# A change to a kernel

A Trainium2 kernel in raw Bass for eight cores. Each change is traced through the code before it is run; then its result is given, and at the end why.

## The inputs

The reference program's inputs, by name, type and shape, before any split over the cores:

~~~text
L0_attn_x: float32 [2, 2048, 256]
L0_attn_wq: float32 [256, 256]
L0_attn_bq: float32 [256]
L0_attn_wu: float32 [256, 256]
L0_attn_bu: float32 [256]
L0_ffn_ln_gamma: float32 [256]
L0_ffn_ln_beta: float32 [256]
L0_ffn_fc1_q: int32 [256, 1024]
L0_ffn_fc1_scales: float32 [2, 1024]
L0_ffn_fc1_bias: float32 [1024]
L0_ffn_fc2_q: int32 [1024, 256]
L0_ffn_fc2_scales: float32 [8, 256]
L0_ffn_fc2_bias: float32 [256]
~~~

## The kernel

This version passes the check below. Parts that the changes do not touch are left out, as marked.

~~~python
from contextlib import ExitStack
import numpy as np
import concourse.bass as bass
import concourse.mybir as mybir
F32 = mybir.dt.float32
F32R = mybir.dt.float32r
I32 = mybir.dt.int32
ALU = mybir.AluOpType
ACT = mybir.ActivationFunctionType
AX = mybir.AxisListType
NCORES = 8
P = 128
EMB = 256
HD = 16
CH = EMB // HD
ROWS = 512
GROUPS = ROWS // P
EH = EMB // P
PLACES = CH // EH
F = 1024
FC = F // P
EPS = 1e-5
SCALE = float(EMB) ** -0.5
# ... lines 24 to 27 left out
QT = 512
QS = P * CH // QT
VW = 32
K_ROWS = 4 * HD
COPIES = P // K_ROWS
LATER = GROUPS - 1
# ... lines 34 to 75 stand in the diff
        return nc.dram_tensor(name, shape, dt, kind=kind).ap()
    n_columns = 5 * EH + FC + FC * EH + EH * FC
    x_rows = dram("x_rows", [GROUPS, P, EMB])
    x_cols = dram("x_cols", [EH, P, ROWS])
    wq_t = dram("wq_t", [P, EH, EMB])
    wu_t = dram("wu_t", [P, EH, EMB])
    fc1_q = dram("fc1_q", [P, EH * F], I32)
    fc2_q = dram("fc2_q", [P, FC * EMB], I32)
    columns = dram("columns", [P, n_columns])
    bq_row = dram("bq_row", [1, EMB])
    out_cols = dram("out_cols", [EH, P, ROWS], kind="ExternalOutput")
    with ExitStack() as ctx:
        def sb(name, shape, dt=F32):
            return ctx.enter_context(nc.sbuf_tensor(name, shape, dt))
        def sem(name):
            return ctx.enter_context(nc.semaphore(name))
        with ExitStack() as early:
# ... lines 93 to 106 stand in the diff
        keys = sb("keys", [P, GROUPS, CH, P], F32R)
        queries = sb("queries", [P, GROUPS, PLACES, P], F32R)
        values = sb("values", [P, GROUPS, CH, VW])
        x_in = sb("x_in", [P, GROUPS, EMB])
        xT = sb("xT", [P, EH, ROWS])
        xn = sb("xn", [P, GROUPS, EMB])
        hn = sb("hn", [P, GROUPS, EMB])
        xnT = sb("xnT", [P, EH, ROWS])
# ... lines 115 to 117 left out
        wq_sb = sb("wq_sb", [P, EH, EMB])
        wu_sb = sb("wu_sb", [P, EH, EMB])
        w1_hi = sb("w1_hi", [P, EH * F], F32R)
        w2_hi = sb("w2_hi", [P, FC * EMB], F32R)
        cols = sb("cols", [P, n_columns])
# ... lines 123 to 128 stand in the diff
        b2_half = sb("b2_half", [P, EH])
        s2_quarter = sb("s2_quarter", [P, EH, FC])
        ident = sb("ident", [P, P])
# ... lines 132 to 139 left out
        length2 = sb("length2", [P, GROUPS, CH])
# ... lines 141 to 145 left out
        excess_top = sb("excess_top", [P, 1])
        excess_all = sb("excess_all", [1, 1])
        wide = sb("wide", [1, 1], I32)
# ... lines 149 to 168 left out
        bq_c, bu_c, gamma_c, beta_c, b2_c = (column(EH) for _ in range(5))
# ... lines 170 to 172 left out
        scores_ps = ctx.enter_context(nc.psum_tensor("scores", [P, SCORE_SLOTS * 2 * QT], F32))
        accs_ps = ctx.enter_context(nc.psum_tensor("accs", [P, 2 * QT], F32))
        score_ps = [scores_ps[:, i * 2 * QT:(i + 1) * 2 * QT] for i in range(SCORE_SLOTS)]
        acc_ps = [accs_ps[:, 0:QT], accs_ps[:, QT:2 * QT]]
        bank = [scores_ps[:, i * QT:(i + 1) * QT] for i in range(2 * SCORE_SLOTS)]
# ... lines 178 to 188 left out
        xn_ready = [sem("xn_first_ready"), sem("xn_rest_ready")]
        hn_ready = sem("hn_ready")
        x0_turned = sem("x0_turned")
        xnT_ready = [sem("xnT_first_ready"), sem("xnT_rest_ready")]
# ... lines 193 to 201 left out
        queries0_ready = sem("queries0_ready")
        keys0_ready = sem("keys0_ready")
        q_cols_ready = sem("q_cols_ready")
        q_hi_ready = sem("q_hi_ready")
        q_lo_ready = sem("q_lo_ready")
        stacked = [None] + [sem(f"stacked{g}") for g in range(1, GROUPS)]
        q_sq_ready = sem("q_sq_ready")
        values_ready = sem("values_ready")
        length2_ready = sem("length2_ready")
        own_top_ready = sem("own_top_ready")
        own_diag_ready = sem("own_diag_ready")
        tops_in_psum = sem("tops_in_psum")
        head_top_ready = sem("head_top_ready")
        shift_ready = sem("shift_ready")
# ... lines 216 to 222 left out
        side_in_psum = sem("side_in_psum")
        side_free = sem("side_free")
# ... lines 225 to 231 left out
        exp_u_ready = sem("exp_u_ready")
        gate_den_ready = sem("gate_den_ready")
# ... lines 234 to 239 stand in the diff
        pv_done = sem("pv_done")
        acc_turned = sem("acc_turned")
# ... lines 242 to 244 left out
        s_in_psum = sem("s_in_psum")
# ... lines 246 to 254 left out
        block = ctx.enter_context(nc.Block())
        PARTS = [slice(0, 1), slice(1, GROUPS)]
        def rows_of(g):
# ... lines 258 to 264 stand in the diff
            return again * GROUPS + g
        def shift_rows(g):
            return (y_hi if g < 2 else y_lo)[0:2, (g % 2) * FC // 2:(g % 2 + 1) * FC // 2, :]\
                .rearrange("r f n -> r (f n)").rearrange("r (c b n) -> r b c n", b=COPIES, n=P)
        STACKS = 2 * COPIES * 4
        def s_place(g, h):
# ... lines 271 to 277 stand in the diff
            sp.dma_start(wq_sb[:, :, :], wq_t).then_inc(wq_loaded, 16)
            sp.dma_start(bq_sb[:, :], bq_row).then_inc(bq_loaded, 16)
# ... lines 280 to 282 left out
            sp.dma_start(w1_int[:, :], fc1_q).then_inc(w_loaded[0], 16)
            sp.dma_start(w2_int[:, :], fc2_q).then_inc(w_loaded[1], 16)
            sp.dma_start(wu_sb[:, :, :], wu_t).then_inc(late_loaded, 16)
            sp.dma_start(xT[:, :, :], x_cols.rearrange("h p n -> p h n")).then_inc(late_loaded, 16)
            def stack(g, part, key_place, query_place):
                flat = part[:, g - 1, :, :].bitcast(F32)
                for copy in range(COPIES):
                    for place in key_place:
                        start = copy * K_ROWS + place * HD
                        sp.dma_start(keys[start:start + HD, g, :, :].bitcast(F32)
                                     .rearrange("d (c h) n -> d c (h n)", h=EH),
                                     flat.rearrange("p h n -> p (h n)")).then_inc(stacked[g], 16)
                    for place in query_place:
                        start = copy * K_ROWS + place * HD
                        sp.dma_start(queries[start:start + HD, g, :, :].bitcast(F32), flat[:, copy, :])\
                            .then_inc(stacked[g], 16)
# ... lines 299 to 407 left out
        def _(act):
# ... lines 409 to 411 left out
            act.activation(xnT[:, :, rows_of(0)], x0_ps.rearrange("p (h n) -> p h n", h=EH), ACT.Copy)\
                .then_inc(xnT_ready[0], 1)
            act.wait_ge(q0_hi_ready, 1)
            act.activation(key_rows[:, :, :, 0, :], q0_hi[:, :, :].bitcast(F32).unsqueeze(2)
                           .to_broadcast([P, CH, 2 * COPIES, HD]), ACT.Copy).then_inc(key_hi_spread, 1)
            act.wait_ge(q0_lo_ready, 1)
            act.activation(query_rows[:, :, 1, :, :], q0_lo[:, :, :].bitcast(F32).unsqueeze(2)
                           .to_broadcast([P, CH, 2, HD]), ACT.Copy).then_inc(query_lo_spread, 1)
            for i in range(2):
                act.wait_ge(query_bank_turned, i + 1)
                act.activation(queries[:, 0, i * 4:(i + 1) * 4, :].rearrange("p c n -> p (c n)"), query_bank[i], ACT.Copy)\
                    .then_inc(queries0_ready, 1)
            def tanh(again, f):
                n = again * FC + f
                act.wait_ge(side_free, side_count(again, FC1 + EH * f + EH - 1))
                if n >= 2:
                    act.wait_ge(y_ready, n - 1)
                act.activation(y_tanh[f % 2], y_pre[:, f % 3, :], ACT.Tanh, scale=0.5).then_inc(y_tanh_ready, 1)
# ... lines 430 to 452 stand in the diff
            with act.If(is_wide):
                for f in range(FC):
# ... lines 455 to 462 stand in the diff
                count = 0
                def link(ins):
# ... lines 465 to 467 left out
                each = range(groups.start, groups.stop)
# ... lines 469 to 504 left out
            def save_values(g, source):
                return dve.tensor_copy(values[:, g, :, 0:HD].rearrange("p (c h) d -> p h c d", h=EH),
                                       source.rearrange("p (h d c) -> p h c d", h=EH, d=HD))
            def lengths(g):
                dve.wait_ge(q_sq_ready, g + 1)
                dve.tensor_reduce(length2[:, g, :], q_sq[:, g, :].rearrange("p (c d) -> p c d", d=HD), AX.X, ALU.add)\
                    .then_inc(length2_ready, 1)
            def own_tops(first, last):
                dve.wait_ge(length2_ready, last)
                dve.tensor_reduce(own_top[:, first:last], length2[:, first:last, :], AX.X, ALU.max).then_inc(own_top_ready, 1)
                dve.wait_ge(own_top_ready, min(first, 1) + 1)
                for g in range(first, last):
                    dve.tensor_scalar(own_diag[:, max(g - 1, 0), :], ident[:, :], own_top[:, g:g + 1], None, ALU.mult)\
                        .then_inc(own_diag_ready, 1)
            def head_shifts(first, last, source):
                dve.tensor_reduce(head_top[:, first:last], source.rearrange("p (g n) -> p g n", n=P), AX.X, ALU.max)\
                    .then_inc(head_top_ready, 1)
                dve.wait_ge(head_top_ready, min(first, 1) + 1)
                dve.tensor_scalar(shift[:, first:last], head_top[:, first:last], -SCALE, None, ALU.mult)\
                    .then_inc(shift_ready, 1)
# ... lines 525 to 538 left out
            dve.tensor_copy(key_rows[:, :, :, 1, :], q0_lo[:, :, :].bitcast(F32).unsqueeze(2)
                            .to_broadcast([P, CH, 2 * COPIES, HD])).then_inc(key_lo_spread, 1)
# ... lines 541 to 543 left out
            def save_keys0(i):
                dve.wait_ge(key_bank_turned, i + 1)
                dve.tensor_copy(keys[:, 0, i * 4:(i + 1) * 4, :].rearrange("p c n -> p (c n)"), key_bank[i])\
                    .then_inc(keys0_ready, 1)
            save_keys0(0)
            dve.wait_ge(tops_in_psum, 1)
            head_shifts(0, 1, top0_ps)
            for i in range(1, 4):
                save_keys0(i)
            for _ in rest:
                pass
# ... lines 555 to 557 left out
                .then_inc(halves_ready, 1)
            for n in range(2):
# ... lines 560 to 566 stand in the diff
                dve.tensor_scalar(hT[:, h, :], bank_of(0, n), gamma_c[:, h:h + 1], beta_c[:, h:h + 1],
                                  ALU.mult, ALU.add).then_inc(side_free, 1)
            def fc1_sum(again, f, k):
                n, m = FC1 + EH * f + k, again * FC + f
                dve.wait_ge(side_in_psum, side_count(again, n))
                pre = y_pre[:, f % 3, :]
                if k == 0:
                    if m >= 3:
                        dve.wait_ge(y_ready, m - 2)
                    dve.tensor_scalar(pre, bank_of(again, n), s1_c[:, f, 0:1], b1_c[:, f:f + 1], ALU.mult, ALU.add)\
                        .then_inc(side_free, 1)
                else:
                    dve.wait_ge(side_free, side_count(again, n - 1))
                    dve.scalar_tensor_tensor(out=pre, in0=bank_of(again, n), scalar=s1_c[:, f, 1:2], in1=pre,
                                             op0=ALU.mult, op1=ALU.add).then_inc(side_free, 1)
            def hidden(again, f):
                m = again * FC + f
                dve.wait_ge(y_tanh_ready, m + 1)
                if m >= 2:
                    dve.wait_ge(y_lo_ready, m - 1)
                dve.scalar_tensor_tensor(out=y[f % 2], in0=y_tanh[f % 2], scalar=1.0, in1=y_pre[:, f % 3, :],
                                         op0=ALU.add, op1=ALU.mult).then_inc(y_ready, 1)
            def seed_u(again):
                dve.wait_ge(halves_ready, 2)
                dve.wait_ge(xnT_ready[0], 1)
                dve.wait_ge(xnT_ready[1], EH)
                for h in range(EH):
                    dve.tensor_scalar(u[:, h, :], xnT[:, h, :], b2_half[:, h:h + 1], None, ALU.add).then_inc(u_seeded, 1)
            def add_z(again, h, f):
                n = FC2 + FC * h + f
                dve.wait_ge(side_in_psum, side_count(again, n))
                if f == 0:
                    dve.wait_ge(u_seeded, EH * (again + 1))
                else:
                    dve.wait_ge(side_free, side_count(again, n - 1))
                dve.scalar_tensor_tensor(out=u[:, h, :], in0=bank_of(again, n), scalar=s2_quarter[:, h, f:f + 1],
                                         in1=u[:, h, :], op0=ALU.mult, op1=ALU.add).then_inc(side_free, 1)
            def clamp_u(again, h):
                dve.wait_ge(side_free, side_count(again, FC2 + FC * (h + 1) - 1))
                dve.tensor_scalar(gate_den[:, h, :], u[:, h, :], LARGEST_EXP, -LARGEST_EXP, ALU.min, ALU.max)\
                    .then_inc(clamped_ready, 1)
            def gate_reciprocal(again, h, g):
                dve.wait_ge(gate_den_ready, again * EH + h + 1)
                dve.reciprocal(gate[:, h, rows_of(g)], gate_den[:, h, rows_of(g)]).then_inc(gate_rec_ready, 1)
            def normalise(again, g):
# ... lines 612 to 638 left out
            def save_s(again, g):
# ... lines 640 to 647 left out
                for h in range(EH):
                    dve.wait_ge(s_in_psum, EH * n + h + 1)
                    s_part, bias = s_place(g, h), bu_c[:, h:h + 1]
                    if g < GROUPS - 1:
                        dve.tensor_scalar(s_cols[:, g, h, :], s_part, bias, None, ALU.add).then_inc(s_saved, 1)
                    else:
                        dve.scalar_tensor_tensor(out=s_cols[:, g, h, :], in0=s_part, scalar=bias, in1=gate[:, h, rows_of(g)],
                                                 op0=ALU.add, op1=ALU.mult).then_inc(s_saved, 1)
# ... lines 656 to 660 left out
            def excesses(part):
                if part < 2:
                    dve.wait_ge(w_hi_ready, part + 1)
                    dve.tensor_reduce(w_top[:, part:part + 1], (w1_hi, w2_hi)[part][:, :].bitcast(F32), AX.X, ALU.max,
                                      apply_absolute_value=True).then_inc(excess_ready, 1)
                    return
                dve.wait_ge(length2_ready, GROUPS)
                dve.tensor_reduce(excess_top[:, :], length2[:, :, :], AX.XY, ALU.max).then_inc(excess_ready, 1)
                dve.wait_ge(excess_ready, 3)
                dve.tensor_scalar(excess[:, 0:2], w_top[:, :], 1.0 / EXACT_INTEGER, None, ALU.mult).then_inc(excess_ready, 1)
                dve.tensor_scalar(excess[:, 2:3], excess_top[:, :], SCALE / BOUND_LIMIT, None, ALU.mult)\
# ... lines 672 to 748 stand in the diff
            with dve.If(is_wide):
                def rest_of_weights(n):
                    dve.wait_ge(w_loaded[n], 32)
                    dve.scalar_tensor_tensor(out=w_lo[:, :], in0=(w1_again, w2_again)[n][:, :], scalar=-128.0,
                                             in1=(w1_hi, w2_hi)[n][:, :].bitcast(F32), op0=ALU.add, op1=ALU.subtract)\
                        .then_inc(w_lo_ready, 1)
                rest_of_weights(0)
                seed_u(1)
                for f in range(FC):
                    for k in range(EH):
                        fc1_sum(1, f, k)
# ... lines 760 to 785 left out
        def _(pe):
            def turn_q(g, place):
                for h in range(EH):
                    mm = pe.transpose(place[:, h * P:(h + 1) * P], q_cols[:, g - 1, h, :], ident[:, :])
# ... lines 790 to 793 left out
            def turn_queries0(i):
                for c in range(4 * i, 4 * i + 4):
                    mm = pe.transpose(query_bank[i][:, (c % 4) * P:(c % 4 + 1) * P], query_rows[:, 2 * c:2 * c + 2, :, :, :]
                                      .bitcast(F32).rearrange("p c l r d -> p (c l r d)"), ident[:, :])
                mm.then_inc(query_bank_turned, 1)
            def turn_keys0(i):
                for t in range(4 * i, 4 * i + 4):
                    mm = pe.transpose(key_bank[i][:, (t % 4) * P:(t % 4 + 1) * P], key_rows[:, t, :, :, :].bitcast(F32)
                                      .rearrange("p r l d -> p (r l d)"), ident[:, :])
                mm.then_inc(key_bank_turned, 1)
            def head_tops(first, last, place):
                mm = pe.matmul(place, ones[:, :], own_diag[:, 0:last - first, :].rearrange("p g n -> p (g n)"),
                               start=True, stop=True)
                return mm
            pe.wait_ge(ident_ready, 2)
            keep_warm(accs_ps, WARM[0])
            pe.wait_ge(xn_ready[0], 1)
            for h in range(EH):
                mm = pe.transpose(x0_ps[:, h * P:(h + 1) * P], xn[:, 0, h * P:(h + 1) * P], ident[:, :])
            mm.then_inc(x0_turned, 1)
# ... lines 814 to 818 left out
            pe.wait_ge(xnT_ready[0], 1)
            for k in range(EH):
                mm = pe.matmul(q0_ps, xnT[:, k, rows_of(0)], wq_sb[:, k, :], start=False, stop=(k == EH - 1))
            mm.then_inc(q0_in_psum, 1)
# ... lines 823 to 825 left out
            turn_keys0(0)
            pe.wait_ge(query_hi_spread, 1)
# ... lines 828 to 844 stand in the diff
                else:
# ... lines 846 to 873 stand in the diff
                    if n == FC1:
# ... lines 875 to 895 stand in the diff
                for b in range(COPIES):
                    half = slice(b * K_ROWS, (b + 1) * K_ROWS)
                    mm = pe.matmul(target[:, b * QT:(b + 1) * QT], keys[half, g, c, :],
                                   queries[half, g, 4 * h:4 * h + 4, :].rearrange("p c n -> p (c n)"),
                                   start=True, stop=not shifted)
                if shifted:
                    for b in range(COPIES):
# ... lines 903 to 925 stand in the diff
                    if not again:
                        pe.wait_ge(values_ready, g + 1)
# ... lines 928 to 938 stand in the diff
                                   skip_group_check=True)
                if c == CH - 1:
                    mm.then_inc(pv_done, 1)
            def project(again, g):
                pe.wait_ge(late_loaded, 32)
# ... lines 944 to 950 stand in the diff
                            mm = pe.matmul(s_place(g, h), wu_sb[:, k, h * P:(h + 1) * P], attn_T[:, k, :],
                                           start=(k == 0), stop=(k == EH - 1))
                    mm.then_inc(s_in_psum, EH)
                else:
                    for k in range(EH):
                        pe.wait_ge(attn_T_ready, EH * n + k + 1)
                        for h in range(EH):
                            mm = pe.matmul(s_place(g, h), wu_sb[:, k, h * P:(h + 1) * P], attn_T[:, k, :],
# ... lines 959 to 990 stand in the diff
            with pe.If(is_wide):
                pe.wait_ge(s_saved, EH * GROUPS)
                pe.wait_ge(w_lo_ready, 1)
# ... lines 994 to 1000 stand in the diff
                        if t:
                            pe.wait_ge(rowmax_reduced, 2 * t + h - 1)
                        score(score_ps[h], t, h, False).then_inc(rowmax_scored, 1)
                pe.wait_ge(row_max_ready, 1)
# ... lines 1005 to 1011 stand in the diff
           L0_ffn_fc1_q, L0_ffn_fc1_scales, L0_ffn_fc1_bias, L0_ffn_fc2_q, L0_ffn_fc2_scales, L0_ffn_fc2_bias):
    from concourse.bass_utils import run_bass_kernel_spmd
    def halves(a):
# ... lines 1015 to 1019 left out
    x = np.asarray(L0_attn_x).reshape(NCORES, ROWS, EMB)
    wq_t = by_place(np.asarray(L0_attn_wq).T).reshape(EH, P, EMB).transpose(1, 0, 2)
    wu_t = np.asarray(L0_attn_wu).T.reshape(EH, 2, EH, 2, HD, EMB).transpose(1, 0, 3, 4, 2, 5).reshape(P, EH, EMB)
# ... lines 1023 to 1032 left out
    for core in range(NCORES):
# ... lines 1034 to 1036 left out
    done = run_bass_kernel_spmd(nc, in_maps, core_ids=list(range(NCORES)))
    rows = [done.results[core]["out_cols"].reshape(EMB, ROWS).T for core in range(NCORES)]
    return np.ascontiguousarray(np.concatenate(rows, axis=0).reshape(shape))
~~~

## The check

Each version is built for the chip and then run in the instruction-level simulator with its race detector on. The run must end, and the outputs must be finite and agree with the reference within bounds. A version can fail by a data race, a semaphore race, a deadlock, NaN or inf, wrong values, a read of memory that it has not written, or a refusal by the build. The simulator fills memory that was never written with NaN and refuses most reads of bytes that still belong to an earlier tile.

## Change 1, to the kernel above

~~~diff
--- before.py
+++ after.py
@@ -34,42 +34,48 @@
 WARM = (34, 6, 6, 18)
 HIDDEN_STEPS = 6
 REST_STEPS = 10
-RING = 9
+RING = 6
 SCORE_SLOTS = 3
 CHUNKS = GROUPS * CH
+HALVES = 2 * CHUNKS
 NEWTON = 3
 TURN_X, PROJECT_Q, ROWS_Q, TURN_H, TOP, FC1, FC2 = 0, 2, 4, 6, 8, 9, 9 + EH * FC
-CHECK = FC2 + EH * FC
-PROJECT_AT = 4
-SIDE_SLOTS = [t for t in range(CHUNKS) if 2 <= t % CH <= CH - 2 and (t < CH or t % CH != PROJECT_AT)][:CHECK + 1]
-def score_units():
-    return [(half, 1) for half in range(2 * CHUNKS)]
-UNITS = score_units()
-UNIT_OF = {first + i: k for k, (first, size) in enumerate(UNITS) for i in range(size)}
-LAST_UNIT_OF_SLOT_BEFORE = [max([UNIT_OF[n - SCORE_SLOTS] for n in range(first, first + size) if n >= SCORE_SLOTS], default=None)
-                            for first, size in UNITS]
-def passes():
-    batches, batch = [[0, 1]], []
-    for k in range(2, len(UNITS)):
-        batch.append(k)
-        if len(batch) == SCORE_SLOTS or k + 1 == len(UNITS):
-            batches.append(batch)
-            batch = []
-    order, t = [], 0
-    for batch in batches:
-        last = t
-        while last < CHUNKS and UNIT_OF[2 * last + 1] <= batch[-1] - SCORE_SLOTS:
-            last += 1
-        order.append((batch, list(range(t, last))))
-        t = last
-    order.append(([], list(range(t, CHUNKS))))
-    return order
-PASSES = passes()
-SCORED_BEFORE = {t: max(k for batch, _ in PASSES[:i + 1] for k in batch) for i, (_, chunks) in enumerate(PASSES) for t in chunks}
-for first, size in UNITS:
-    assert first % RING + size <= RING and first % SCORE_SLOTS + size <= SCORE_SLOTS
-for n in range(RING, 2 * CHUNKS):
-    assert SCORED_BEFORE[(n - RING) // 2] < UNIT_OF[n]
+SIDE = FC2 + EH * FC
+PROJECT_FROM = 4
+FIRST_SIDE = 2
+FULL_PERIODS = range(1, 14)
+def pe_order():
+    steps, half, t = [(range(0, SCORE_SLOTS), False, range(0), False)], SCORE_SLOTS, 0
+    for period in range(-(-CHUNKS // 3)):
+        full = period in FULL_PERIODS
+        for halves, before, chunks, behind in ((2, full, 1, True), (3, full, 2, False), (1, False, 0, not full)):
+            steps.append((range(half, min(half + halves, HALVES)), before, range(t, min(t + chunks, CHUNKS)), behind))
+            half, t = steps[-1][0].stop, steps[-1][2].stop
+    return steps
+STEPS = pe_order()
+def side_order():
+    places, unit, projected = {}, 0, 0
+    for i, (halves, before, chunks, behind) in enumerate(STEPS):
+        for behind_chunks, wanted, weighed in ((False, before, chunks.start), (True, behind, chunks.stop)):
+            g, c = divmod(weighed - 1, CH)
+            if not wanted or weighed <= FIRST_SIDE or weighed - 1 >= CHUNKS - 1 or (c < 1 and g) or c > CH - 2:
+                continue
+            if projected < g and c >= PROJECT_FROM:
+                places[i, behind_chunks] = ("project", projected), weighed - 1, halves.stop - 1
+                projected += 1
+            elif unit < SIDE:
+                places[i, behind_chunks] = unit, weighed - 1, halves.stop - 1
+                unit += 1
+    assert unit == SIDE and projected == GROUPS - 1
+    return places
+SIDE_PLACES = side_order()
+SIDE_AT = {unit: weighed for unit, weighed, _ in SIDE_PLACES.values() if unit in range(SIDE)}
+SCORED_AT = {unit: half for unit, _, half in SIDE_PLACES.values()}
+PROJECT_AT = {unit[1]: weighed for unit, weighed, _ in SIDE_PLACES.values() if unit not in range(SIDE)}
+HEAD_OF_SIDE = [(SIDE_AT[n] - 1) // CH for n in range(SIDE)]
+WEIGHED_BEFORE = {n: chunks.start for halves, _, chunks, _ in STEPS for n in halves}
+for n in range(RING, HALVES):
+    assert (n - RING) // 2 < WEIGHED_BEFORE[n]
 def build_program():
     nc = bass.Bass("TRN2", target_bir_lowering=False, num_devices=NCORES)
     def dram(name, shape, dt=F32, kind="ExternalInput"):
@@ -93,14 +99,12 @@
             w1_again = early.enter_context(nc.sbuf_tensor("w1_again", [P, EH * F], I32))
             w2_again = early.enter_context(nc.sbuf_tensor("w2_again", [P, FC * EMB], I32))
             w_lo = early.enter_context(nc.sbuf_tensor("w_lo", [P, FC * EMB], F32R))
+            w1_int = early.enter_context(nc.sbuf_tensor("w1_int", [P, EH * F], I32))
+            w2_int = early.enter_context(nc.sbuf_tensor("w2_int", [P, FC * EMB], I32))
             key_rows = early.enter_context(nc.sbuf_tensor("key_rows", [P, CH, 2 * COPIES, 2, HD], F32R))
             query_rows = early.enter_context(nc.sbuf_tensor("query_rows", [P, CH, 2, 2, HD], F32R))
-            w1_int = early.enter_context(nc.sbuf_tensor("w1_int", [P, EH * F], I32))
-            w2_int = early.enter_context(nc.sbuf_tensor("w2_int", [P, FC * EMB], I32))
             q0_hi = early.enter_context(nc.sbuf_tensor("q0_hi", [P, CH, HD], F32R))
             q0_lo = early.enter_context(nc.sbuf_tensor("q0_lo", [P, CH, HD], F32R))
-            q_cols = early.enter_context(nc.sbuf_tensor("q_cols", [P, LATER, EH, P], F32))
-            own_diag = early.enter_context(nc.sbuf_tensor("own_diag", [P, LATER, P], F32))
         ring = sb("ring", [P, RING, 2 * QT])
         y_hi = sb("y_hi", [P, FC, ROWS], F32R)
         y_lo = sb("y_lo", [P, FC, ROWS], F32R)
@@ -123,6 +127,8 @@
         bq_sb = sb("bq_sb", [1, EMB])
         q_hi = sb("q_hi", [P, LATER, EH, P], F32R)
         q_lo = sb("q_lo", [P, LATER, EH, P], F32R)
+        q_cols = sb("q_cols", [P, LATER, EH, P])
+        own_diag = sb("own_diag", [P, LATER, P])
         q_sq = sb("q_sq", [P, GROUPS, EMB])
         y_pre = sb("y_pre", [P, 3, ROWS])
         u = sb("u", [P, EH, ROWS])
@@ -234,6 +240,7 @@
         gate_rec_ready = sem("gate_rec_ready")
         gate_ready = sem("gate_ready")
         excess_ready = sem("excess_ready")
+        check_in_psum = sem("check_in_psum")
         wide_ready = sem("wide_ready")
         scored = sem("scored")
         exped = sem("exped")
@@ -258,7 +265,6 @@
             return slice(g * P, (g + 1) * P)
         def rows_of_part(n):
             return slice(PARTS[n].start * P, PARTS[n].stop * P)
-        SIDE = CHECK + 1
         def side_count(again, n):
             return SIDE + n - FC1 + 1 if again else n + 1
         def group_count(again, g):
@@ -271,7 +277,7 @@
             return acc_ps[g % 2][:, h * P:(h + 1) * P] if g < GROUPS - 1 else bank[h][:, 0:P]
         query_bank = [bank[4], acc_ps[0]]
         key_bank = [bank[5], acc_ps[1], acc_ps[0], acc_ps[1]]
-        x0_ps, q0_ps, top0_ps = bank[0][:, 0:EH * P], bank[1][:, 0:EMB], bank[5][:, 0:P]
+        x0_ps, q0_ps, top0_ps = bank[0][:, 0:EH * P], bank[1][:, 0:EMB], bank[3][:, 0:P]
         @block.sync
         def _(sp):
             sp.dma_start(x_in[:, 0, :], x_rows[0]).then_inc(x_loaded[0], 16)
@@ -430,23 +436,20 @@
             def exp_u(again, h):
                 act.wait_ge(clamped_ready, again * EH + h + 1)
                 act.activation(gate_den[:, h, :], gate_den[:, h, :], ACT.Exp, scale=-1.0).then_inc(exp_u_ready, 1)
-            def exponential(again, k):
-                first, size = UNITS[k]
-                g = first // (2 * CH)
-                if not again and first % (2 * CH) == 0:
+            def exponential(again, n):
+                g = n // (2 * CH)
+                if not again and n % (2 * CH) == 0:
                     act.wait_ge(shift_ready, min(g, 1) + 1)
-                act.wait_ge(scored, again * len(UNITS) + k + 1)
-                slot, place = first % SCORE_SLOTS, first % RING
-                act.activation(ring[:, place:place + size, :].rearrange("p s n -> p (s n)"),
-                               scores_ps[:, slot * 2 * QT:(slot + size) * 2 * QT], ACT.Exp,
+                act.wait_ge(scored, again * HALVES + n + 1)
+                act.activation(ring[:, n % RING, :], score_ps[n % SCORE_SLOTS], ACT.Exp,
                                bias=0.0 if again else shift[:, g:g + 1], scale=SCALE).then_inc(exped, 1)
-            for k in range(len(UNITS)):
-                exponential(0, k)
+            for n in range(HALVES):
+                exponential(0, n)
                 for f in range(FC):
-                    if k == SCORED_BEFORE[SIDE_SLOTS[FC1 + EH * f + 1]] + 1:
+                    if n == SCORED_AT[FC1 + EH * f + 1]:
                         tanh(0, f)
                 for h in range(EH):
-                    if k == SCORED_BEFORE[SIDE_SLOTS[FC2 + FC * (h + 1) - 1]] + 2:
+                    if n == SCORED_AT[FC2 + FC * (h + 1) - 1] + 2:
                         exp_u(0, h)
             act.wait_ge(wide_ready, 1)
             is_wide = act.value_load(wide[0:1, 0:1])
@@ -455,8 +458,8 @@
                     tanh(1, f)
                 for h in range(EH):
                     exp_u(1, h)
-                for k in range(len(UNITS)):
-                    exponential(1, k)
+                for n in range(HALVES):
+                    exponential(1, n)
         @block.vector
         def _(dve):
             def layer_norm(src, dst, groups, step, loaded, done):
@@ -560,7 +563,7 @@
                 dve.wait_ge(xn_ready[n], PARTS[n].stop - PARTS[n].start)
             hidden_norm = layer_norm(xn, hn, slice(0, GROUPS), ln_step[2], None, hn_ready)
             def bank_of(again, n):
-                return acc_ps[1 if again else (SIDE_SLOTS[n] // CH + 1) % 2]
+                return acc_ps[1 if again else (HEAD_OF_SIDE[n] + 1) % 2]
             def turn_h(h):
                 n = TURN_H + h
                 dve.wait_ge(side_in_psum, n + 1)
@@ -672,77 +675,82 @@
                     .then_inc(excess_ready, 1)
                 dve.wait_ge(excess_ready, 5)
                 dve.tensor_reduce(excess_top[:, :], excess[:, :], AX.X, ALU.max).then_inc(excess_ready, 1)
-            for t in range(CHUNKS):
-                g, c = divmod(t, CH)
-                if g and c == 0:
-                    normalise(0, g - 1)
-                    if g == 1:
-                        seed_u(0)
-                    if g < 3:
-                        excesses(g - 1)
-                if g and c == PROJECT_AT:
-                    save_s(0, g - 1)
-                if t in SIDE_SLOTS:
-                    n = SIDE_SLOTS.index(t)
-                    if n < PROJECT_Q:
-                        h = n - TURN_X
-                        dve.wait_ge(side_in_psum, n + 1)
-                        dve.tensor_copy(xnT[:, h, rows_of_part(1)], bank_of(0, n)[:, 0:LATER * P]).then_inc(xnT_ready[1], 1)
-                        dve.wait_ge(xnT_ready[1], h + 1)
-                        dve.sem_inc(side_free, 1)
-                    elif n < ROWS_Q:
-                        h = n - PROJECT_Q
-                        dve.wait_ge(side_in_psum, n + 1)
-                        dve.tensor_scalar(q_cols[:, :, h, :], bank_of(0, n)[:, 0:LATER * P].rearrange("p (g n) -> p g n", n=P),
-                                          bq_c[:, h:h + 1], None, ALU.add).then_inc(q_cols_ready, 1)
-                        dve.wait_ge(q_cols_ready, h + 1)
-                        dve.sem_inc(side_free, 1)
-                    elif n < TURN_H:
-                        groups = (1, 2) if n == ROWS_Q else (3,)
-                        dve.wait_ge(side_in_psum, n + 1)
-                        for i, q in enumerate(groups):
-                            save_values(q, bank_of(0, n)[:, i * EMB:(i + 1) * EMB]).then_inc(values_ready, 1)
-                        dve.wait_ge(values_ready, groups[-1] + 1)
-                        dve.sem_inc(side_free, 1)
-                    elif n < TOP:
-                        turn_h(n - TURN_H)
-                        if n == TURN_H:
-                            for q in range(1, GROUPS):
-                                lengths(q)
-                            own_tops(1, GROUPS)
-                    elif n == TOP:
-                        dve.wait_ge(side_in_psum, n + 1)
-                        head_shifts(1, GROUPS, bank_of(0, n)[:, 0:LATER * P])
-                        dve.wait_ge(shift_ready, 2)
-                        dve.sem_inc(side_free, 1)
-                    elif n < FC2:
-                        fc1_sum(0, *divmod(n - FC1, EH))
-                    elif n < CHECK:
-                        add_z(0, *divmod(n - FC2, FC))
+            def side(n):
+                if n < PROJECT_Q:
+                    h = n - TURN_X
+                    dve.wait_ge(side_in_psum, n + 1)
+                    dve.tensor_copy(xnT[:, h, rows_of_part(1)], bank_of(0, n)[:, 0:LATER * P]).then_inc(xnT_ready[1], 1)
+                    dve.wait_ge(xnT_ready[1], h + 1)
+                    dve.sem_inc(side_free, 1)
+                elif n < ROWS_Q:
+                    h = n - PROJECT_Q
+                    dve.wait_ge(side_in_psum, n + 1)
+                    dve.tensor_scalar(q_cols[:, :, h, :], bank_of(0, n)[:, 0:LATER * P].rearrange("p (g n) -> p g n", n=P),
+                                      bq_c[:, h:h + 1], None, ALU.add).then_inc(q_cols_ready, 1)
+                    dve.wait_ge(q_cols_ready, h + 1)
+                    dve.sem_inc(side_free, 1)
+                elif n < TURN_H:
+                    groups = (1, 2) if n == ROWS_Q else (3,)
+                    dve.wait_ge(side_in_psum, n + 1)
+                    for i, q in enumerate(groups):
+                        save_values(q, bank_of(0, n)[:, i * EMB:(i + 1) * EMB]).then_inc(values_ready, 1)
+                    dve.wait_ge(values_ready, groups[-1] + 1)
+                    dve.sem_inc(side_free, 1)
+                elif n < TOP:
+                    turn_h(n - TURN_H)
+                    if n == TURN_H:
+                        for q in range(1, GROUPS):
+                            lengths(q)
+                        own_tops(1, GROUPS)
+                elif n == TOP:
+                    dve.wait_ge(side_in_psum, n + 1)
+                    head_shifts(1, GROUPS, bank_of(0, n)[:, 0:LATER * P])
+                    dve.wait_ge(shift_ready, 2)
+                    dve.sem_inc(side_free, 1)
+                elif n < FC2:
+                    fc1_sum(0, *divmod(n - FC1, EH))
+                else:
+                    add_z(0, *divmod(n - FC2, FC))
+                if FC1 + EH + 1 <= n < FC1 + EH * (FC + 1) + 1 and (n - FC1 - 1) % EH == 0:
+                    hidden(0, (n - FC1 - 1) // EH - 1)
+                if n < TURN_H - 1:
+                    for _ in range(HIDDEN_STEPS):
+                        next(hidden_norm, None)
+                if n == TURN_H - 1:
+                    for _ in hidden_norm:
+                        pass
+                if n == FC2 + FC:
+                    excesses(2)
+                if n >= FC2 and (n - FC2 + 1) % FC == 0:
+                    clamp_u(0, (n - FC2) // FC)
+            def side_at(i, behind):
+                if (i, behind) in SIDE_PLACES:
+                    what = SIDE_PLACES[i, behind][0]
+                    if what in range(SIDE):
+                        side(what)
                     else:
-                        dve.wait_ge(side_in_psum, n + 1)
-                        dve.tensor_reduce(excess_all[:, :], bank_of(0, n)[0:1, 0:P], AX.X, ALU.max).then_inc(excess_ready, 1)
-                        dve.wait_ge(excess_ready, 7)
-                        dve.sem_inc(side_free, 1)
-                        dve.tensor_scalar(wide[:, :], excess_all[:, :], 1.0, None, ALU.is_gt).then_inc(wide_ready, 1)
-                    if FC1 + EH + 1 <= n < FC1 + EH * (FC + 1) + 1 and (n - FC1 - 1) % EH == 0:
-                        hidden(0, (n - FC1 - 1) // EH - 1)
-                    if n < TURN_H - 1:
-                        for _ in range(HIDDEN_STEPS):
-                            next(hidden_norm, None)
-                    if n == TURN_H - 1:
-                        for _ in hidden_norm:
-                            pass
-                    if n == FC2 + FC:
-                        excesses(2)
-                    if n >= FC2 and (n - FC2 + 1) % FC == 0:
-                        clamp_u(0, (n - FC2) // FC)
-                for g in range(GROUPS):
-                    if t == SIDE_SLOTS[FC2 + FC] + 2 + g:
-                        gate_reciprocal(0, 0, g)
-                    if t == SIDE_SLOTS[-1] + 3:
-                        gate_reciprocal(0, 1, g)
+                        save_s(0, what[1])
+            for i, (_, _, chunks, _) in enumerate(STEPS):
+                side_at(i, False)
+                for t in chunks:
+                    g, c = divmod(t, CH)
+                    if c == CH - 1 and g < GROUPS - 1:
+                        normalise(0, g)
+                        if g == 0:
+                            seed_u(0)
+                        if g < 2:
+                            excesses(g)
+                    for q in range(GROUPS):
+                        if t == SIDE_AT[FC2 + FC] + 2 + q:
+                            gate_reciprocal(0, 0, q)
+                        if t == SIDE_AT[SIDE - 1] + 2:
+                            gate_reciprocal(0, 1, q)
+                side_at(i, True)
             normalise(0, GROUPS - 1)
+            dve.wait_ge(check_in_psum, 1)
+            dve.tensor_reduce(excess_all[:, :], acc_ps[0][0:1, 0:P], AX.X, ALU.max).then_inc(excess_ready, 1)
+            dve.wait_ge(excess_ready, 7)
+            dve.tensor_scalar(wide[:, :], excess_all[:, :], 1.0, None, ALU.is_gt).then_inc(wide_ready, 1)
             save_s(0, GROUPS - 1)
             dve.wait_ge(wide_ready, 1)
             is_wide = dve.value_load(wide[0:1, 0:1])
@@ -828,17 +836,21 @@
             pe.wait_ge(query_lo_spread, 1)
             turn_queries0(0)
             turn_queries0(1)
+            pe.wait_ge(own_diag_ready, 1)
+            head_tops(0, 1, top0_ps).then_inc(tops_in_psum, 1)
             turn_keys0(1)
             def side(again, n):
-                place = acc_ps[1 if again else (SIDE_SLOTS[n] // CH + 1) % 2]
+                place = acc_ps[1 if again else (HEAD_OF_SIDE[n] + 1) % 2]
                 done = side_count(again, n)
-                if n:
-                    pe.wait_ge(side_free, done - 1)
-                if not again and SIDE_SLOTS[n] >= CH:
-                    g, c = divmod(SIDE_SLOTS[n], CH)
-                    pe.wait_ge(acc_turned, EH * g)
-                    if c > PROJECT_AT:
+                if not again and HEAD_OF_SIDE[n]:
+                    g = HEAD_OF_SIDE[n]
+                    if HEAD_OF_SIDE[n - 1] < g:
+                        pe.wait_ge(acc_turned, EH * g)
+                    if SIDE_AT[n - 1] <= PROJECT_AT[g - 1] <= SIDE_AT[n]:
                         pe.wait_ge(s_saved, EH * g)
+                def side_is_free():
+                    if n:
+                        pe.wait_ge(side_free, done - 1)
                 if again:
                     w1, w2 = [w_lo, w_lo, w1_hi, w1_hi], [w_lo, w_lo, w2_hi, w2_hi]
                     parts = [1, 0, 1, 0]
@@ -846,28 +858,33 @@
                     w1, w2, parts = [w1_hi] * 2, [w2_hi] * 2, [1, 0]
                 if n < PROJECT_Q:
                     h = n - TURN_X
-                    pe.wait_ge(xn_ready[1], LATER)
                     if n == 0:
                         pe.wait_ge(keys0_ready, 4)
+                    pe.wait_ge(xn_ready[1], LATER)
+                    side_is_free()
                     for i in range(LATER):
                         mm = pe.transpose(place[:, i * P:(i + 1) * P], xn[:, 1 + i, h * P:(h + 1) * P], ident[:, :])
                 elif n < ROWS_Q:
                     h = n - PROJECT_Q
                     pe.wait_ge(xnT_ready[1], EH)
+                    side_is_free()
                     for k in range(EH):
                         mm = pe.matmul(place[:, 0:LATER * P], wq_sb[:, k, h * P:(h + 1) * P], xnT[:, k, rows_of_part(1)],
                                        start=(k == 0), stop=(k == EH - 1))
                 elif n < TURN_H:
                     pe.wait_ge(q_cols_ready, EH)
+                    side_is_free()
                     for i, g in enumerate((1, 2) if n == ROWS_Q else (3,)):
                         mm = turn_q(g, place[:, i * EMB:(i + 1) * EMB])
                 elif n < TOP:
                     h = n - TURN_H
                     pe.wait_ge(hn_ready, GROUPS)
+                    side_is_free()
                     for g in range(GROUPS):
                         mm = pe.transpose(place[:, g * P:(g + 1) * P], hn[:, g, h * P:(h + 1) * P], ident[:, :])
                 elif n == TOP:
                     pe.wait_ge(own_diag_ready, GROUPS)
+                    side_is_free()
                     mm = head_tops(1, GROUPS, place[:, 0:LATER * P])
                 elif n < FC2:
                     f, k = divmod(n - FC1, EH)
@@ -875,21 +892,20 @@
                         pe.wait_ge(hT_hi_ready, EH)
                         pe.wait_ge(hT_lo_ready, EH)
                         pe.wait_ge(w_hi_ready, 1)
+                    side_is_free()
                     for i, (w, lo) in enumerate(zip(w1, parts)):
                         mm = pe.matmul(place, w[:, k * F + f * P:k * F + (f + 1) * P], (hT_hi, hT_lo)[lo][:, k, :],
                                        start=(i == 0), stop=(i == len(parts) - 1))
-                elif n < CHECK:
+                else:
                     h, f = divmod(n - FC2, FC)
                     if n == FC2:
                         pe.wait_ge(w_hi_ready, 2)
                     pe.wait_ge(y_hi_ready, again * FC + f + 1)
                     pe.wait_ge(y_lo_ready, again * FC + f + 1)
+                    side_is_free()
                     for i, (w, lo) in enumerate(zip(w2, parts)):
                         mm = pe.matmul(place, w[:, f * EMB + h * P:f * EMB + (h + 1) * P], (y_hi, y_lo)[lo][:, f, :],
                                        start=(i == 0), stop=(i == len(parts) - 1))
-                else:
-                    pe.wait_ge(excess_ready, 6)
-                    mm = pe.transpose(place[0:1, 0:P], excess_top[:, :], ident[:, :])
                 mm.then_inc(side_in_psum, 1)
             def score(target, t, h, shifted):
                 g, c = divmod(t, CH)
@@ -903,23 +919,21 @@
                         mm = pe.matmul(target[:, b * QT:(b + 1) * QT], ones_r[:, :], shift_rows(g)[:, b, 4 * h:4 * h + 4, :],
                                        start=False, stop=True)
                 return mm
-            def score_unit(again, k):
-                first, size = UNITS[k]
-                if LAST_UNIT_OF_SLOT_BEFORE[k] is not None:
-                    pe.wait_ge(exped, again * len(UNITS) + LAST_UNIT_OF_SLOT_BEFORE[k] + 1)
-                for half in range(first, first + size):
-                    t, h = divmod(half, 2)
-                    g, c = divmod(t, CH)
-                    if not again and g == 0:
+            def score_half(again, n):
+                t, h = divmod(n, 2)
+                g, c = divmod(t, CH)
+                if not again and g == 0:
+                    if c % 4 == 0 and h == 0:
                         pe.wait_ge(keys0_ready, c // 4 + 1)
-                        if t == 0:
-                            pe.wait_ge(queries0_ready, h + 1)
-                        if k == 2:
-                            pe.wait_ge(head_top_ready, 1)
-                    elif not again and c == 0 and h == 0:
-                        pe.wait_ge(stacked[g], 16 * STACKS)
-                    mm = score(score_ps[half % SCORE_SLOTS], t, h, again)
-                mm.then_inc(scored, 1)
+                    if t == 0:
+                        pe.wait_ge(queries0_ready, h + 1)
+                    if n == 1:
+                        pe.wait_ge(head_top_ready, 1)
+                elif not again and c == 0 and h == 0:
+                    pe.wait_ge(stacked[g], 16 * STACKS)
+                if n >= SCORE_SLOTS:
+                    pe.wait_ge(exped, again * HALVES + n - SCORE_SLOTS + 1)
+                score(score_ps[n % SCORE_SLOTS], t, h, again).then_inc(scored, 1)
             def weigh(again, t):
                 g, c = divmod(t, CH)
                 if c == 0:
@@ -928,11 +942,11 @@
                         if g == 0:
                             pe.wait_ge(value_ones_ready, 1)
                             pe.wait_ge(keys0_ready, CH // 4)
-                        pe.wait_ge(side_free, len([s for s in SIDE_SLOTS if s < t]))
+                        pe.wait_ge(side_free, len([n for n in SIDE_AT if SIDE_AT[n] <= t]))
                     n = group_count(again, g)
                     if n >= 2:
                         pe.wait_ge(s_saved, EH * (n - 1))
-                pe.wait_ge(exped, again * len(UNITS) + UNIT_OF[2 * t + 1] + 1)
+                pe.wait_ge(exped, again * HALVES + 2 * t + 2)
                 for q in range(QS):
                     mm = pe.matmul(acc_ps[g % 2][q * VW:(q + 1) * VW, :], values[:, g, c, :],
                                    ring[:, (2 * t + q // 2) % RING, q % 2 * QT:(q % 2 + 1) * QT], start=(c == 0), stop=(c == CH - 1),
@@ -944,7 +958,7 @@
                 n = group_count(again, g)
                 if g < GROUPS - 1:
                     if not again:
-                        pe.wait_ge(side_free, len([s for s in SIDE_SLOTS if s < (g + 1) * CH + PROJECT_AT]))
+                        pe.wait_ge(side_free, len([n for n in range(SIDE) if SCORED_AT[n] < SCORED_AT["project", g]]))
                     pe.wait_ge(attn_T_ready, EH * (n + 1))
                     for h in range(EH):
                         for k in range(EH):
@@ -959,32 +973,30 @@
                                            start=(k == 0), stop=(k == EH - 1))
                             if k == EH - 1:
                                 mm.then_inc(s_in_psum, 1)
+            def side_at(again, i, behind):
+                if (i, behind) in SIDE_PLACES:
+                    what = SIDE_PLACES[i, behind][0]
+                    if what not in range(SIDE):
+                        project(again, what[1])
+                    elif not again:
+                        side(again, what)
             def attention(again):
-                for i, (batch, chunks) in enumerate(PASSES):
-                    for k in batch:
-                        score_unit(again, k)
-                    if i == 0 and not again:
-                        pe.wait_ge(own_diag_ready, 1)
-                        head_tops(0, 1, top0_ps).then_inc(tops_in_psum, 1)
-                        pe.wait_ge(queries0_ready, 2)
-                        turn_keys0(2)
-                        pe.wait_ge(keys0_ready, 2)
-                        turn_keys0(3)
+                for i, (halves, _, chunks, _) in enumerate(STEPS):
+                    for n in halves:
+                        score_half(again, n)
+                        if n == 1 and not again:
+                            turn_keys0(2)
+                            pe.wait_ge(keys0_ready, 2)
+                            turn_keys0(3)
+                    side_at(again, i, False)
                     for t in chunks:
-                        first = t == chunks[0]
-                        if first:
-                            side_of(again, t)
                         weigh(again, t)
-                        if not first:
-                            side_of(again, t)
+                    side_at(again, i, True)
+                if not again:
+                    pe.wait_ge(excess_ready, 6)
+                    pe.transpose(acc_ps[0][0:1, 0:P], excess_top[:, :], ident[:, :]).then_inc(check_in_psum, 1)
                 keep_warm(score_ps[2], WARM[3])
                 project(again, GROUPS - 1)
-            def side_of(again, t):
-                g, c = divmod(t, CH)
-                if g and c == PROJECT_AT:
-                    project(again, g - 1)
-                elif not again and t in SIDE_SLOTS:
-                    side(again, SIDE_SLOTS.index(t))
             attention(0)
             pe.wait_ge(wide_ready, 1)
             is_wide = pe.value_load(wide[0:1, 0:1])
@@ -994,7 +1006,7 @@
                 for n in range(FC1, FC2):
                     side(1, n)
                 pe.wait_ge(w_lo_ready, 2)
-                for n in range(FC2, CHECK):
+                for n in range(FC2, SIDE):
                     side(1, n)
                 for t in range(CHUNKS):
                     for h in range(2):
@@ -1005,7 +1017,7 @@
                 pe.transpose(score_ps[2][0:CHUNKS, 0:P], row_max[:, :], ident[:, :]).then_inc(row_max_turned, 1)
                 pe.wait_ge(ones_r_ready, 1)
                 pe.wait_ge(shift_stacked, 16 * 4)
-                pe.wait_ge(side_free, side_count(1, CHECK - 1))
+                pe.wait_ge(side_free, side_count(1, SIDE - 1))
                 attention(1)
     return nc
 def kernel(L0_attn_x, L0_attn_wq, L0_attn_bq, L0_attn_wu, L0_attn_bu, L0_ffn_ln_gamma, L0_ffn_ln_beta,
~~~

### Trace

1. Hunks in order.
 - Constants: `RING` 9 to 6, `HALVES`, `STEPS`, `SIDE_PLACES` replace `UNITS` and `PASSES`; the check is no longer a side unit.
 - Early SBUF: `w1_int`, `w2_int` move ahead of `key_rows`; `q_cols`, `own_diag` leave the early region.
 - `check_in_psum` is new; `SIDE` is global; `top0_ps` moves from bank[5] to bank[3].
 - ACT: `exponential` goes per half; new places for `tanh` and `exp_u`.
 - DVE: `bank_of` by `HEAD_OF_SIDE`; `side`, `side_at`; `normalise` at c == 15; check at the end.
 - PE: `head_tops` earlier, waits in `side` reordered, `score_half`, `weigh`, `project` counts, `side_at`, check transpose at the end of `attention`.

2. `STEPS`. The lead step scores halves 0..2. Period p scores 6p+3, 6p+4, weighs chunk 3p; scores 6p+5..6p+7, weighs 3p+1, 3p+2; scores 6p+8. Ring of 6: half 6p+3 reuses the place of 6p-3, chunk 3p-2, already weighed; 6p+7 replaces 6p+1, chunk 3p, weighed before; 6p+8 replaces 6p+2, chunk 3p+1, weighed. The exponential waits for `scored`, whose matmul follows those weighs on PE, and the Trainium skill (TensorE) says matmuls complete in program order. The build assertion holds, and the ring closes.

3. Deadlock between scores and weighs? Half n waits `exped` n-2, an earlier half. Chunk 3p needs `exped` 6p+2 with 6p+5 scored; chunk 3p+2 needs 6p+6 with 6p+8 scored. No cycle.

4. Side places, written as t = weighed-1 and last scored half. FC1 = 9, FC2 = 25, SIDE = 41.
 - p0: unit 0 at t=2, half 8. A full period gives places t = 3p-1 and 3p (half 6p+4), then 3p (half 6p+7).
 - p1: units 1, 2, 3; p2: 4, 5, 6; p3: 7, 8, 9; p4: 10, 11, 12; p5: 13 at t=14, the two at c=15 skipped.
 - p6: 14 at 17, 15 and 16 at 18. p7: project 0 at t=20 (half 46), then 17, 18 at 21. p8: 19..21; p9: 22..24; p10: 25..27; p11: t=32 skipped, 28, 29 at 33.
 - p12: unit 30 at t=35 (half 76, before chunk 36), project 1 at t=36 (half 76, behind chunk 36), unit 31 at t=36 (half 79).
 - p13: 32..34. Then 35 at 42, 36 at 44, 37 at 45, 38 at 50, 39 at 51 (half 106), project 2 at 53 (half 110), 40 at 54 (half 112).
 All 41 units and 3 projections are placed; the assertions pass.

5. Early PSUM. `top0_ps` in bank[3] belongs to score slot 1; half 1 waits `head_top_ready` 1 before writing it. Half 2 writes banks 4 and 5; `keys0_ready` 1 and both `queries0_ready` waits precede it. `turn_keys0(2)` into acc_ps[0] comes after `queries0_ready` 2, and `turn_keys0(3)` waits `keys0_ready` 2. Closed. The producer of `own_diag` 0 is in left-out lines.

6. Early SBUF layout. In KiB: w1_again 0-8, w2_again 8-16, w_lo 16-24, w1_int 24-32, w2_int 32-40, key_rows 40-48, query_rows 48-52, q0_hi and q0_lo 52-54. Ring takes 0-24, y_hi 24-40, y_lo 40-56. The integer weights lay under y_hi before too (ring was 0-36, key_rows 24-32, query_rows 32-36, w1_int and w2_int 36-52). Does y_lo overwrite live key_rows? Their PE reads precede unit 0, which waits `keys0_ready` 4; y_lo follows FC1 units, so that closes. The ring shrinks by 12 KiB, so space does not get tighter from the moved 4.5 KiB.

7. Sides against the accumulators. Head g weighs into acc_ps[g % 2], and a unit uses the other bank. `weigh` at t=32 waits `side_free` for units with SIDE_AT <= 32, which is 28, covering 0..27; at t=48 it is 38. First unit of head 1 is 14: it waits `acc_turned` 2. Unit 17 waits `s_saved` 2, unit 31 waits `s_saved` 4 (35 <= 36 <= 36), unit 40 waits 6. DVE runs `normalise` at t = 15, 31, 47, before the units that need it. These close.

8. The other direction: a projection overwriting a unit's bank. `s_place(g, h)` is `acc_ps[g % 2]` for g < 3, and units of head g+1 use acc_ps[(g+2) % 2], the same bank. The guard is
 `len([n for n in range(SIDE) if SCORED_AT[n] < SCORED_AT["project", g]])`.
 - g=0: SCORED_AT below 46: unit 16 has 43, unit 17 has 46 and is issued later. The count is 17, which is right.
 - g=2: below 110: unit 39 has 106, count 40, right.
 - g=1: below 76: unit 29 has 73 and unit 30 has 76. The count is 30, covering units 0..29 only. Unit 30 is in the same step as the project, issued before `weigh(36)`, while the project is behind it. Strict `<` drops it.

9. Does another wait order unit 30's reader before project 1? Unit 30 is FC2 with h=0, f=5; its bank is acc_ps[(2+1) % 2] = acc_ps[1]. DVE `add_z` reads all of it and only then raises `side_free` to 31. PE after unit 30: `weigh(36)` waits `exped` 74; c is 4, so no head-start wait applies. Then `project(0, 1)`: `late_loaded`, `side_free` 30, `attn_T_ready` 4.
 - `attn_T_ready` 4 belongs to head 1, whose `normalise(0, 1)` is called on DVE at t=31, ahead of unit 30 on that queue. Its body is left out, but its call precedes, so nothing there can follow unit 30's read.
 - `exped` 74: ACT's last `tanh` is at half 61 (unit 24), and `exp_u(0, 0)` is at SCORED_AT[32]+2 = 84. No ACT wait before half 73 reaches unit 30.
 The projection then starts matmuls on acc_ps[1][:, 0:128] while `add_z` may be reading that bank. PE program order covers only the unit's own write, not the DVE read. The Trainium skill (PSUM) makes a TensorE write against a VectorE read of one bank and quadrant a collision.

10. Remaining: the check transpose into acc_ps[0] waits `excess_ready` 6, raised at unit 33, not at unit 40. Is unit 40's read open? `exp_u(0, 1)` sits on ACT after half 114 and waits `clamped_ready` 2, which follows `side_free` 41 on DVE; later weighs wait for later `exped`. That orders it. ACT `tanh(f)` at its own SCORED_AT waits for a unit whose preceding weigh needs no later half: for t=3p, `exped` 6p+2 against half 6p+4. `hidden(7)` comes at unit 26, before unit 32 needs it. No deadlock appears.

11. Weighing. Ring, score slots, early overlays and check close. The one open pair is unit 30's `add_z` read of acc_ps[1] and project 1's matmul write: `side_free` is waited to 30 where 31 is needed, and nothing else supplies the order. It is unordered on every schedule, even if timing keeps the two apart. The forecast is a data race reported on that PSUM bank.

Verdict before the run: it fails with a data race (chance of passing: 6 in 100).

### Result

The version failed with a data race.

~~~text
PsumBankConflict: PSUM bank conflict (core 0): DVE READ(accs) and the earlier PE WRITE(accs) both use PSUM bank 7, partitions 0-31, and nothing orders them: the earlier instruction is PE instruction #455 and engine DVE is only synchronized with PE instructions through #447.
Prior Instruction I-2514 :  PE Matmult out=[dt.float32@accs_set+640:[[1024, 128], [1, 128]]] in=[dt.float32@attn_T_set+128:[[256, 128], [1, 128]], dt.float32@wu_sb_set+384:[[512, 128], [1, 128]]] start_tensor_calc=False stop_tensor_calc=True tile_size=(128, 128) tile_position=(0, 0)  update:S[s_in_psum]+=2
Current Instruction I-1218 : DVE TensorScalarPtr out=[dt.float32@u_set:[[1024, 128], [1, 512]]] in=[dt.float32@accs_set+512:[[1024, 128], [1, 512]], dt.float32@s2_quarter_set+5:[[16, 128], [1, 1]], dt.float32@u_set:[[1024, 128], [1, 512]]] op0=AluOpType.mult reverse0=False op1=AluOpType.add reverse1=False apply_transpose=False is_tensor_scalar_addr=False is_scalar_tensor_tensor=True is_tensor_tensor_scan=False negate_second_output=False  update:S[side_free]++1
~~~

## Trying a fix

Steps 8 and 9 found it: PE #455 is project 1's last matmul (accs+640, `s_in_psum`+=2). The DVE READ is `add_z` of unit 30, shown by `s2_quarter`+5. PsumBankConflict names their shared bank 7, left open by `side_free` 30 where 31 is needed.

~~~diff
--- before.py
+++ after.py
@@ -959,5 +959,5 @@
                 if g < GROUPS - 1:
                     if not again:
-                        pe.wait_ge(side_free, len([n for n in range(SIDE) if SCORED_AT[n] < SCORED_AT["project", g]]))
+                        pe.wait_ge(side_free, len([n for n in range(SIDE) if SIDE_AT[n] < PROJECT_AT[g]]))
                     pe.wait_ge(attn_T_ready, EH * (n + 1))
                     for h in range(EH):
~~~

Comparing `SIDE_AT` with `PROJECT_AT` puts unit 30 (35 < 36) under the guard and leaves out unit 31 (36). The three counts become 17, 31 and 40, exactly the units PE issued before each projection, so no wait asks for a later unit. A `<=` on `SCORED_AT` would count unit 17 before project 0 and deadlock. No space changes. The remaining risk is a second fault in the reordered schedule or left-out lines, hidden by this one. Chance of passing: 80 in 100.

The patched version passed the check.

The pass confirms that waiting for `side_free` 31 before project 1 cures the fault in the simulator; the patched version was not run on a chip. Projects 0 and 2 keep their counts of 17 and 40, so only project 1 waits for a higher count, and no part of the change is lost. The new comparison is strict too: a unit placed before a project at the same weighed chunk would be dropped. This schedule has none.

## Why change 1 failed

The rule is the message's, and the Trainium skill (PSUM) states it too: a TensorE write and a VectorE read of one bank and quadrant together collide on the chip. Before the change the guard counted the entries of `SIDE_SLOTS` before the project's chunk, and a chunk after the first head held a unit or a project, not both, so that count was the issue order. Nothing orders the pair in the failing version, so a chip is exposed; whether they meet in time was not run.

The trace in hindsight. The forecast before the run was right, and steps 8 and 9 decided it. Recounting step 4 from `side_order` gives the stated places; for p5 the weighed chunks are 14, 15, 15. Step 7 does not list the wait of unit 32 for `s_saved` 4 (36 <= 36 <= 38), which repeats that of unit 31 and does no harm. Steps 5 and 9 leaned on left-out lines: the producer of `own_diag` 0 and the body of `normalise`. The failing run settles that nothing hidden orders project 1 behind the DVE read of unit 30. The pass of the patched version agrees with the ring, overlay and deadlock closings, in simulation only.

To carry over. When work is moved into steps with a place before and a place behind the chunks, count the waits from the issue order itself; a strict comparison on a key that two places of one step share drops the earlier one.
